# A change to a kernel

A Trainium2 kernel in raw Bass. Each change is traced through the code before it is run; then its result is given, and at the end why.

## The inputs

From the reference program:

~~~python
kernel_name = 'mk_gnn_resnorm_d1_gnn_r8_120e50'
_drawn_inputs = setup_inputs
def setup_inputs(seed: int=0):
    np.random.seed(seed)
    _w = jnp.asarray
    def _rec_inputs():
        import jax
        import jax.numpy as jnp
        _gk = jax.random.key(seed)
        x = -0.000202 + 1 * jax.random.normal(jax.random.fold_in(_gk, 1), (6250, 128), jnp.float32)
        src = jax.random.randint(jax.random.fold_in(_gk, 2), (100000,), 0, 6250, jnp.int32)
        dst = jnp.minimum((6250 * jax.random.uniform(jax.random.fold_in(_gk, 3), (100000,)) ** 2.0).astype(jnp.int32), 49999)
        _o = jnp.argsort(dst, stable=True)
        src = src[_o]
        dst = dst[_o]
        edge_attr_128 = -8.16379e-05 + 0.999858 * jax.random.normal(jax.random.fold_in(_gk, 12), (100000, 128), jnp.float32)
        return (x, src, dst, edge_attr_128)
    x, src, dst, edge_attr_128 = _rec_inputs()
    def _L0_gnn_setup():
        import jax, jax.numpy as jnp
        import numpy as np
        N, E, D = (6250, 100000, 128)
        SLOPE = 0.2
        key = jax.random.key(seed)
        ks = jax.random.split(key, 8)
        x = jax.random.normal(ks[0], (N, D), dtype=jnp.float32)
        alpha = jax.random.normal(ks[1], (E, D), dtype=jnp.float32)
        Wl = jax.random.normal(ks[2], (D, D), dtype=jnp.float32) / np.sqrt(D).astype(np.float32)
        bl = jax.random.normal(ks[3], (D,), dtype=jnp.float32) * 0.01
        Wr = jax.random.normal(ks[4], (D, D), dtype=jnp.float32) / np.sqrt(D).astype(np.float32)
        br = jax.random.normal(ks[5], (D,), dtype=jnp.float32) * 0.01
        src = jax.random.randint(ks[6], (E,), 0, N, dtype=jnp.int64)
        dst = jax.random.randint(ks[7], (E,), 0, N, dtype=jnp.int64)
        return {'x': x, 'alpha': alpha, 'Wl': Wl, 'bl': bl, 'Wr': Wr, 'br': br, 'src': src, 'dst': dst}
    _L0_gnn_all = _L0_gnn_setup()
    _L0_gnn_in = {k: v for k, v in _L0_gnn_all.items() if k in ('Wl', 'bl', 'Wr', 'br')}
    del _L0_gnn_all
    return {'x': x, 'src': src, 'dst': dst, 'edge_attr_128': edge_attr_128, 'L0_gnn_Wl': _L0_gnn_in['Wl'], 'L0_gnn_bl': _L0_gnn_in['bl'], 'L0_gnn_Wr': _L0_gnn_in['Wr'], 'L0_gnn_br': _L0_gnn_in['br']}
def setup_inputs(seed=0):
    import zlib
    import numpy as np
    out = dict(_drawn_inputs(seed))
    spreads = {}
    factors = {'L0_gnn_bl': 8.0, 'L0_gnn_br': 8.0}
    for name, (base, spread) in spreads.items():
        noise = np.random.default_rng([zlib.crc32(name.encode()), seed]).standard_normal(out[name].shape)
        drawn = base * np.exp(spread * noise) if base else spread * noise
        out[name] = jnp.asarray(drawn.astype(out[name].dtype))
    for name, factor in factors.items():
        out[name] = (out[name] * factor).astype(out[name].dtype)
    return out
~~~

## The kernel

This version passes the check below. Parts that the changes do not touch are left out, as marked.

~~~python
def build_gnn_layer(nc, x, src, dst, edge_attr, w_left, b_left, w_right, b_right, out):
    from contextlib import ExitStack
    import concourse.bass as bass
    from concourse import mybir
    f32, i32, bf16 = mybir.dt.float32, mybir.dt.int32, mybir.dt.bfloat16
    ALU = mybir.AluOpType
    ACT = mybir.ActivationFunctionType
    EngineType = mybir.EngineType
    P = 128
    N, D = x.shape
    E = src.shape[0]
    BLOCKS = -(-N // P)
    ROWS_LAST = N - (BLOCKS - 1) * P
    WIDE = 4
    CHUNKS = -(-E // (8 * P)) * 8
    SHORT = CHUNKS * P - E
    CR, SR = CHUNKS // 8, SHORT // 8
    SPLIT = SHORT * (P - 1)
    PAIRS = CHUNKS + BLOCKS - 1
    STEPS = PAIRS // WIDE
    PR = PAIRS // 8
    GE = WIDE * P
    ROW = 2 * D
    SLOTS = 8
    ATTRS = 5
    LINES = 5
    EDGES = 8
    FIRST = 6
    FRONT = 16
    BIG = 1.0e38
    SLOPE = 0.2
    EPS = 1.0e-5
    TINY = 1.0e-15
    FAR = 16384.0
    CW = 2 * P + 1
    CH = 7
    QUAD = 4
    EARLY = 3
    SHARED = 8
    MOST = 4
    QUADS = -(-BLOCKS // QUAD)
    ACC = (BLOCKS + WIDE - 1) * P
    SPARE = ACC
    RECIP = [STEPS - 7, STEPS - 5, STEPS - 4, STEPS - 3, STEPS - 2, STEPS - 1, STEPS]
    READY = [(CH * (c + 1) + CHUNKS - 2) // WIDE for c in range(CH)]
    assert all(a > b for a, b in zip(RECIP, READY))
    assert D == P and SHORT % 8 == 0 and PAIRS % 8 == 0 and BLOCKS % CH == 0
    assert CR <= P and PR <= P and ROWS_LAST < P and SPLIT + (CHUNKS - SHORT) * P == E
    rows_dram = nc.dram_tensor("gather_rows", [N, ROW], f32, kind="Internal").ap()
    chunk_dram = nc.dram_tensor("chunk_rows", [CHUNKS, CW], i32, kind="Internal").ap()
    line_dram = nc.dram_tensor("step_lines", [STEPS, 5 * GE], bf16, kind="Internal").ap()
    ctx = ExitStack()
    with ctx:
        def sb(name, shape, dt=f32):
            return ctx.enter_context(nc.sbuf_tensor(name, shape, dt))
        def pb(name, shape=(P, 512), dt=f32):
            return ctx.enter_context(nc.psum_tensor(name, list(shape), dt))
        def sem(name):
            return ctx.enter_context(nc.semaphore(name))
        right = sb("right", [P, BLOCKS, 3, D], bf16)
        right_f = right[:, :, :, :].rearrange("p b h d -> p (b h d)")
        recip = right_f[:, 0:2 * BLOCKS * D].bitcast(f32)
        xT_all = right_f[:, BLOCKS * D:3 * BLOCKS * D].bitcast(f32).rearrange("p (b d) -> p b d", b=BLOCKS)
        acc = sb("acc", [P, 2, ACC + 4])
        table = acc[:, :, :].rearrange("p c n -> p (c n)")[:, 0:BLOCKS * ROW].rearrange("p (b c) -> p b c", b=BLOCKS)
        x_all, left_all = table[:, :, 0:D], table[:, :, D:ROW]
        attr = sb("attr", [P, ATTRS, WIDE, D])
        line = sb("line", [P, LINES, GE + 2], bf16)
        edge = sb("edge", [P, EDGES, GE], bf16)
        nodeT = sb("nodeT", [P, P], bf16)
        xg = sb("xg", [P, SLOTS, WIDE, ROW])
        srcT = sb("srcT", [P, PAIRS], i32)
        onehot = sb("onehot", [P, 3, WIDE, P])
# ... lines 74 to 76 left out
        B = sb("B", [P, 3, GE])
# ... lines 78 to 100 left out
        both = sb("both", [P, 1, D])
# ... lines 102 to 138 left out
        ps_x = [ps_z, ps_F]
        ps_left = [ps_sT, ps_u[0]]
        ps_right = [ps_u[1][:, :], ps_q[:, :], ps_w[:, 0, :], ps_w[:, 1, :]]
        ps_wT = ps_q
        ps_count = ps_w
        ps_col = ps_w[:, 1, 400:408]
        ps_t = [ps_z, ps_F]
        ps_y = [(ps_u[0][:, :], ps_u[1][:, :]), (ps_sT[:, :], ps_q[:, :]),
                (ps_z[:, :], ps_F[:, :]), (ps_w[:, 0, :], ps_w[:, 1, :])]
        c_set = sem("c_set"); c_id = sem("c_id"); c_iota = sem("c_iota"); c_done = sem("c_done"); node_ok = sem("node_ok"); p_in = sem("p_in"); none_ok = sem("none_ok")
        w_in_s = sem("w_in_s"); b_in_s = sem("b_in_s"); x_in = [sem(f"x_in{i}") for i in range(CH)]
        chunks_out = sem("chunks_out"); hits_ok = sem("hits_ok");
        col_ps = sem("col_ps"); at_ok = sem("at_ok"); pair_in = sem("pair_in"); srcf_ok = sem("srcf_ok")
        rel_ok = sem("rel_ok"); sq_ok = sem("sq_ok"); high_ok = sem("high_ok"); t_ps = sem("t_ps"); src_sb = sem("src_sb"); lines_ok = sem("lines_ok")
        lines_out = sem("lines_out"); more_out = sem("more_out"); step_ok = sem("step_ok"); step_in = sem("step_in")
        right_ps = sem("right_ps"); r_ok = sem("r_ok"); rv_ok = sem("rv_ok"); zero_ok = sem("zero_ok"); edge_set = sem("edge_set"); wT_ps = sem("wT_ps"); wT_sb = sem("wT_sb")
        xT_ps = sem("xT_ps"); xT_sb = sem("xT_sb"); h_ps = sem("h_ps"); left_ok = sem("left_ok"); high_r = sem("high_r"); mid_ps = sem("mid_ps"); mid_r = sem("mid_r"); low_ps = sem("low_ps"); bias_ok = sem("bias_ok"); edge_ok = sem("edge_ok");
        rows_out = [sem(f"rows_out{i}") for i in range(QUADS)]; dv = sem("dv"); const_ok = sem("const_ok")
        spare_ok = sem("spare_ok")
        attr_in = [sem(f"attr_in{i}") for i in range(ATTRS)]
        line_in = [sem(f"line_in{i}") for i in range(LINES)]
        edge_in = [sem(f"edge_in{i}") for i in range(EDGES)]
        rows_in = [sem(f"rows_in{i}") for i in range(SLOTS)]
        q_ps = sem("q_ps"); qT_ps = sem("qT_ps"); oh_ok = sem("oh_ok"); ohT_ok = sem("ohT_ok")
        u_ps = sem("u_ps"); v_ok = sem("v_ok"); s_ok = sem("s_ok"); sT_ps = sem("sT_ps")
        F_ok = sem("F_ok"); B_ok = sem("B_ok"); z_ok = sem("z_ok"); gap_ok = sem("gap_ok"); fixed = sem("fixed"); had_ok = sem("had_ok")
        z_ps = sem("z_ps"); e_ok = sem("e_ok"); e2_ok = sem("e2_ok"); factor_ok = sem("factor_ok"); msg_ok = sem("msg_ok")
        sums_ps = sem("sums_ps"); kept = sem("kept"); rest_ok = sem("rest_ok")
        xf_in = [sem(f"xf_in{i}") for i in range(CH)]
        ratio_ok = sem("ratio_ok"); recip_ok = sem("recip_ok"); near_ok = sem("near_ok"); log_ok = sem("log_ok"); yv_ok = sem("yv_ok"); o_ps = sem("o_ps"); shift_ok = sem("shift_ok")
        stats_ok = sem("stats_ok"); rstd_ok = sem("rstd_ok"); y_ok = sem("y_ok"); var_ok = sem("var_ok"); logs_ok = sem("logs_ok")
        out_s = [sem("out_s0"), sem("out_s1")]
        xf = [xg[:, c, :, :].rearrange("p i d -> p (i d)")[:, 0:CH * D]
              .rearrange("p (b d) -> p b d", b=CH) for c in range(CH)]
        SURE = "the tables are counted on the chip from dst, whose values are nodes"
        def regs(engine, at, tops):
            loaded = nc.values_load_multi_w_load_instructions(
                at, engines=[engine], min_val=0, max_val=max(tops), skip_runtime_bounds_check_because=SURE)[1]
            return [nc.s_assert_within(a, min_val=0, max_val=b, skip_runtime_bounds_check_because=SURE)
                    for a, b in zip(loaded, tops)]
        LAST = (SPARE, BLOCKS * P, P, BLOCKS * P)
        def has(k):
            return 0 <= k < STEPS
        block = ctx.enter_context(nc.Block())
        @block.sync
        def _(sp):
            sp.dma_start(w_in[:, 0, :], w_left).then_inc(w_in_s, 16)
            sp.dma_start(w_in[:, 1, :], w_right).then_inc(w_in_s, 16)
            for c in range(CH):
                b0, b1 = c * CH, min((c + 1) * CH, BLOCKS - 1)
                if c == 1:
                    sp.wait_ge(p_in, 80)
                if c == CH - 1:
                    sp.wait_ge(c_set, 1)
                    sp.dma_start(x_all[0:ROWS_LAST, BLOCKS - 1, :], x[(BLOCKS - 1) * P:N, :])\
                        .then_inc(x_in[c], 16)
                sp.dma_start(x_all[:, b0:b1, :],
                             x[b0 * P:b1 * P, :].rearrange("(b p) d -> p b d", p=P)).then_inc(x_in[c], 16)
                if c == 0:
                    for h, b_in in ((0, b_left), (1, b_right)):
                        sp.dma_start(bias[:, h, :], b_in.rearrange("(a n) -> a n", a=1).broadcast_to([P, D])).then_inc(b_in_s, 16)
                if c == 1:
                    sp.dma_start(chunk_dram[0:SHORT, 0:P], bass.AP(src.tensor, 0, [[P - 1, SHORT], [1, P]])).then_inc(chunks_out, 16)
                    sp.dma_start(chunk_dram[SHORT:CHUNKS, 0:P], src[SPLIT:E].rearrange("(c e) -> c e", e=P)).then_inc(chunks_out, 16)
                    sp.dma_start(chunk_dram[1:SHORT, P:CW], bass.AP(dst.tensor, P - 2, [[P - 1, SHORT - 1], [1, P + 1]]))\
                        .then_inc(chunks_out, 16)
                    sp.dma_start(chunk_dram[SHORT:CHUNKS, P:CW], bass.AP(dst.tensor, SPLIT - 1, [[P, CHUNKS - SHORT], [1, P + 1]]))\
                        .then_inc(chunks_out, 16)
                    sp.dma_start(chunk_dram[0:1, P + 1:CW], dst[0:P].rearrange("(a e) -> a e", a=1)).then_inc(chunks_out, 16)
                    sp.wait_ge(none_ok, 1)
                    sp.dma_start(chunk_dram[0:1, P:P + 1], none[:, :]).then_inc(chunks_out, 16)
            last128 = (BLOCKS - 1) * P
            for q in range(QUADS):
                sp.wait_ge(left_ok, q + 1)
                b0, b1 = q * QUAD, min((q + 1) * QUAD, BLOCKS - 1)
                if q == QUADS - 1:
                    sp.dma_start(rows_dram[last128:N, :], table[0:ROWS_LAST, BLOCKS - 1, :]).then_inc(rows_out[q], 16)
                else:
                    sp.dma_start(rows_dram[b0 * P:b1 * P, :].rearrange("(b p) c -> p b c", p=P),
                                 table[:, b0:b1, :]).then_inc(rows_out[q], 16)
            sp.wait_ge(step_ok, 1)
            for i, row in ((0, 0), (3, 96)):
                sp.dma_start(step_t[row:row + 1, :].rearrange("a (p c) -> a p c", p=PR),
                             step_i[:, i, :, :].rearrange("p s c -> p (s c)")).then_inc(step_in, 16)
            sp.wait_ge(zero_ok, 1)
            sp.dma_start(step_pe[32:33, 0:STEPS, 0:4].rearrange("a (p s) c -> a p s c", s=2), step_i[:, 1, :, :]).then_inc(step_in, 16)
            sp.dma_start(step_pe[32:33, 4:STEPS + 4, 4:8].rearrange("a (p s) c -> a p s c", s=2), step_i[:, 2, :, :])\
                .then_inc(step_in, 16)
            sp.wait_ge(step_in, 64)
            def attr_of(k):
                first = regs(EngineType.SP, step_t[0:1, 4 * k:4 * k + 4], (E - P,) * 4)
                if k >= ATTRS:
                    sp.wait_ge(v_ok, k - ATTRS + 1)
                for i in range(WIDE):
                    sp.dma_start(attr[:, k % ATTRS, i, :], edge_attr[bass.ds(first[i], P), :])\
                        .then_inc(attr_in[k % ATTRS], 16)
            def edge_of(k):
                if k >= EDGES:
                    sp.wait_ge(q_ps, k - EDGES + 1)
                    sp.wait_ge(qT_ps, k - EDGES + 1)
                if k < FIRST:
                    sp.dma_start(edge[2:6, k, :], lines[k // 2:k // 2 + 1, k % 2, 1:5, :]).then_inc(edge_in[k], 16)
                else:
                    sp.dma_start(edge[2:6, k % EDGES, :], line_dram[k:k + 1, GE:5 * GE].rearrange("a (r e) -> (a r) e", r=4))\
                        .then_inc(edge_in[k % EDGES], 16)
            def line_of(k):
                if k >= LINES:
                    sp.wait_ge(B_ok, k - LINES + 1)
                sp.dma_start(line[:, k % LINES, 0:GE], line_dram[k:k + 1, 0:GE].broadcast_to([P, GE]))\
                    .then_inc(line_in[k % LINES], 16)
# ... lines 249 to 269 left out
            for c in range(CH):
                b0, b1 = c * CH, min((c + 1) * CH, BLOCKS - 1)
                sp.wait_ge(msg_ok, STEPS - SLOTS + 1 + c)
                if c == CH - 1:
                    sp.dma_start(xf[c][0:ROWS_LAST, CH - 1, :], x[(BLOCKS - 1) * P:N, :]).then_inc(xf_in[c], 16)
                sp.dma_start(xf[c][:, 0:b1 - b0, :],
                             x[b0 * P:b1 * P, :].rearrange("(b p) d -> p b d", p=P)).then_inc(xf_in[c], 16)
            for c in range(CH):
                b0, b1 = c * CH, min((c + 1) * CH, BLOCKS - 1)
                sp.wait_ge(y_ok, c + 1)
                sp.wait_ge(yv_ok, c + 1)
                if c == CH - 1:
                    sp.dma_start(out[(BLOCKS - 1) * P:N, :], y[0:ROWS_LAST, c % 2, CH - 1, :])\
                        .then_inc(out_s[c % 2], 16)
                sp.dma_start(out[b0 * P:b1 * P, :].rearrange("(b p) d -> p b d", p=P),
                             y[:, c % 2, 0:b1 - b0, :]).then_inc(out_s[c % 2], 16)
            sp.wait_ge(out_s[0], 16 * 5)
            sp.wait_ge(out_s[1], 16 * 3)
        @block.gpsimd
        def _(pool):
            nc.gpsimd.memset(ident[:, :], 0.0).then_inc(c_id, 1)
            nc.gpsimd.iota(iota_i, [[1, 8], [8, PR]], base=0, channel_multiplier=0).then_inc(c_iota, 1)
            nc.gpsimd.iota(eight_i[:, :], [[1, 8]], base=0, channel_multiplier=8).then_inc(c_iota, 1)
            pool.wait_ge(c_id, 1)
            nc.gpsimd.affine_select(out=ident[:, :], in_=ident[:, :], compare_op=ALU.not_equal, fill=1.0,
                                    base=0, pattern=[[-1, P]], channel_multiplier=1).then_inc(c_id, 1)
            nc.gpsimd.memset(x_all[:, BLOCKS - 1, :], 0.0).then_inc(c_set, 1)
            nc.gpsimd.memset(edge[:, :, :], 1.0).then_inc(edge_set, 1)
            pool.wait_ge(c_id, 2)
            n_c = [0]
            def after(ins):
                n_c[0] += 1
                ins.then_inc(c_done, 1)
                pool.wait_ge(c_done, n_c[0])
            G = nc.gpsimd
            G.tensor_scalar(minus[:, :], ident[:, :], -1.0, None, ALU.mult).then_inc(c_set, 1)
            after(G.iota(iota_p[:, :], [[1, P]], base=0, channel_multiplier=0))
            after(G.tensor_copy(iota_n[:, :], iota_p[:, :]))
            after(G.tensor_tensor(n2[:, :], iota_n[:, :], iota_n[:, :], ALU.mult))
            after(G.tensor_copy(node_h[:, :], n2[:, :]))
            after(G.tensor_tensor(n2[:, :], n2[:, :], node_h[:, :], ALU.subtract))
            after(G.tensor_scalar(total[:, :], node_h[:, :], ident[:, 0:1], None, ALU.mult))
            for j, source in ((1, n2), (2, iota_n)):
                after(G.tensor_scalar(n_part[:, :], source[:, :], ident[:, j:j + 1], None, ALU.mult))
                after(G.tensor_tensor(total[:, :], total[:, :], n_part[:, :], ALU.add))
            after(G.tensor_tensor(node_c[:, :], ident[:, 3:4], ident[:, 4:5], ALU.add))
            G.tensor_scalar(nodeT[:, :], total[:, :], node_c[:, 0:1], None, ALU.add).then_inc(node_ok, 1)
            G.tensor_scalar(node[:, :], total[:, :], node_c[:, 0:1], ident[:, 5:6], ALU.add, ALU.add).then_inc(node_ok, 1)
            pool.wait_ge(c_set, 2)
            G.tensor_copy(minus_b[:, :], minus[:, :]).then_inc(node_ok, 1)
            pool.wait_ge(chunks_out, 96)
            pool.wait_ge(at_ok, 1)
            for t in range(8):
                pool.indirect_dma_start(
                    out=pair_i[:, t, :], out_offset=None, in_=chunk_dram,
                    in_offset=bass.IndirectOffsetOnAxis(ap=chunk_at[:, t:t + 1], axis=0),
                ).then_inc(pair_in, 16)
            pool.wait_ge(src_sb, 2)
            for q in range(QUADS):
                pool.wait_ge(rows_out[q], 16)
            for k in range(STEPS):
                if k == 5:
                    pool.wait_ge(lines_out, 16)
                    pool.wait_ge(more_out, 16)
                    for i in range(FIRST):
                        pool.wait_ge(edge_in[i], 16)
                if k >= SLOTS:
                    pool.wait_ge(msg_ok, k - SLOTS + 1)
                for i in range(WIDE):
                    pool.indirect_dma_start(
                        out=xg[:, k % SLOTS, i, :], out_offset=None, in_=rows_dram,
                        in_offset=bass.IndirectOffsetOnAxis(ap=srcT[:, k * WIDE + i:k * WIDE + i + 1], axis=0),
                    ).then_inc(rows_in[k % SLOTS], 16)
            for c in range(CH):
                cols = slice(c * CH * P, (c + 1) * CH * P)
                pool.wait_ge(recip_ok, c + 1)
                G.tensor_tensor(acc[:, 1, cols], acc[:, 1, cols], recip[:, cols], ALU.mult).then_inc(near_ok, 1)
                G.tensor_tensor(acc[:, 0, cols], acc[:, 0, cols], recip[:, cols], ALU.mult).then_inc(near_ok, 1)
        @block.tensor
        def _(pe):
            pe.wait_ge(c_id, 2)
            pe.wait_ge(c_set, 1)
            pe.wait_ge(w_in_s, 32)
            for h in range(2):
                nc.tensor.transpose(ps_wT[:, h * D:(h + 1) * D], w_in[:, h, :], ident[:, :]).then_inc(wT_ps, 1)
            def flip(q):
                blocks = range(q * QUAD, min((q + 1) * QUAD, BLOCKS))
                c = blocks[-1] // CH
                pe.wait_ge(x_in[c], 16 + 16 * (c == CH - 1))
                if q >= 2:
                    pe.wait_ge(xT_sb, q - 1)
                for b in blocks:
                    last = nc.tensor.transpose(ps_x[q % 2][:, (b % QUAD) * P:(b % QUAD + 1) * P],
                                               x_all[:, b, :], ident[:, :])
                last.then_inc(xT_ps, 1)
            def left(q):
                pe.wait_ge(xT_sb, q + 1)
                if q >= 2:
                    pe.wait_ge(left_ok, q - 1)
                n = min(QUAD, BLOCKS - q * QUAD)
                for i in range(n):
                    last = nc.tensor.matmul(ps_left[q % 2][:, i * D:(i + 1) * D], xT_all[:, q * QUAD + i, :],
                                            wT[:, 0:D], start=(i == 0), stop=(i == n - 1), skip_group_check=True)
                last.then_inc(h_ps, 1)
            def right_of(q):
                if q == 1:
                    pe.wait_ge(wT_sb, 1)
                if q == 3:
                    pe.wait_ge(at_ok, 1)
                if 4 <= q < 4 + SHARED:
                    pe.wait_ge(r_ok, q - 3)
                if q >= 4 + SHARED:
                    pe.wait_ge(rv_ok, q - 3 - SHARED)
                n = min(QUAD, BLOCKS - q * QUAD)
                for i in range(n):
                    last = nc.tensor.matmul(ps_right[q % 4][:, i * D:(i + 1) * D], xT_all[:, q * QUAD + i, :],
                                            wT[:, D:2 * D], start=(i == 0), stop=False, skip_group_check=True)
                last.then_inc(right_ps, 1)
            def less(q, h):
                if h == 0:
                    pe.wait_ge(high_r, q + 1)
                else:
                    pe.wait_ge(mid_r, q + 1)
                n = min(QUAD, BLOCKS - q * QUAD)
                nc.tensor.matmul(ps_right[q % 4][:, 0:n * D], minus_b[:, :], right[:, q * QUAD:q * QUAD + n, h, :],
                                 start=False, stop=(h == 1), skip_group_check=True).then_inc(mid_ps if h == 0 else low_ps, 1)
            def rights(t):
                if t < QUADS:
                    right_of(t)
                if 0 <= t - 1 < QUADS:
                    less(t - 1, 0)
                if 0 <= t - 2 < QUADS:
                    less(t - 2, 1)
            def across(tile, t0, bank):
                for t in range(4):
                    last = nc.tensor.transpose(bank[:, t * PR:(t + 1) * PR], tile[:, t0 + t, :], ident[0:PR, 0:PR])
                last.then_inc(t_ps, 1)
            flip(0)
            flip(1)
            pe.wait_ge(wT_sb, 1)
            for q in range(QUADS):
# ... lines 411 to 413 left out
                if q == 2:
                    pe.wait_ge(hits_ok, 8)
                    for t in range(8):
                        last = nc.tensor.matmul(ps_col[0:PR, t:t + 1], hits[:, 1, t * PR:(t + 1) * PR], ones_b[0:CR, 0:1],
                                                start=(t == 0), stop=(t == 7), skip_group_check=True)
                    last.then_inc(col_ps, 1)
            pe.wait_ge(xT_sb, QUADS)
            pe.wait_ge(srcf_ok, 1)
            across(src_f, 0, ps_t[0])
# ... lines 423 to 425 left out
            rights(1)
            for t in range(2, QUADS + 2):
                rights(t)
            pe.wait_ge(left_ok, QUADS)
            pe.wait_ge(r_ok, SHARED)
            pe.wait_ge(rv_ok, QUADS - SHARED)
            pe.wait_ge(edge_ok, 1)
            pe.wait_ge(src_sb, 2)
            pe.wait_ge(spare_ok, 1)
            pe.wait_ge(step_in, 64)
            pe.wait_ge(c_set, 2)
            def opening(c):
                pe.wait_ge(xf_in[c], 16 + 16 * (c == CH - 1))
                if c == 0:
                    pe.wait_ge(v_ok, STEPS)
                if c == 1:
                    pe.wait_ge(z_ok, STEPS)
                    pe.wait_ge(oh_ok, STEPS)
                if c == 2:
                    pe.wait_ge(msg_ok, STEPS)
                if c == 3:
                    pe.wait_ge(kept, STEPS)
                if c >= 4:
                    pe.wait_ge(y_ok, c - 3)
                    pe.wait_ge(yv_ok, c - 3)
                for bank, b0, n in zip(ps_y[c % 4], (0, QUAD), (QUAD, CH - QUAD)):
                    nc.tensor.matmul(bank[:, 0:n * D], ident[:, :], xf[c][:, b0:b0 + n, :], start=True, stop=False)
            def products(c):
                pe.wait_ge(ratio_ok, c + 1)
                for bank, b0, n in zip(ps_y[c % 4], (0, QUAD), (QUAD, CH - QUAD)):
                    for i in range(n):
                        at = (c * CH + b0 + i) * P
                        last = nc.tensor.matmul(bank[:, i * D:(i + 1) * D], acc[:, 1, at:at + P],
                                                minus[:, :], start=False, stop=(i == n - 1))
                last.then_inc(o_ps, 1)
            def body(k):
                if has(k + 3) or has(k - 1):
                    numbers = regs(EngineType.PE, step_pe[32:33, k + 3, :], (BLOCKS - 1,) * 4 + ((WIDE - 1) * P,) * 4)
                    at, place = numbers[0:4], numbers[4:8]
                if has(k + 1):
# ... lines 466 to 468 left out
                    for i in range(WIDE):
                        last = nc.tensor.transpose(ps_sT[:, i * P:(i + 1) * P], s[:, (k + 1) % 2, i, :], ident[:, :])
                    last.then_inc(sT_ps, 1)
                if has(k + 3):
                    u, j = ps_u[(k + 3) % 2], (k + 3) % SLOTS
# ... lines 474 to 478 left out
                    for i in range(WIDE):
                        for h in range(3):
                            last = nc.tensor.matmul(u[:, i * D:(i + 1) * D], onehotT[:, (k + 3) % 2, i * P:(i + 1) * P],
                                                    right[:, bass.ds(at[i], 1), h, :].rearrange("p a d -> p (a d)"),
                                                    start=False, stop=(i == WIDE - 1 and h == 2))
                    last.then_inc(u_ps, 1)
                if has(k + 4):
                    j = (k + 4) % EDGES
# ... lines 487 to 489 left out
                    elif k >= -3:
                        pe.wait_ge(ohT_ok, k + 4)
                    nc.tensor.matmul(ps_q[:, :], nodeT[:, :], edge[:, j, :], start=True, stop=True).then_inc(qT_ps, 1)
                if has(k):
                    pe.wait_ge(z_ok, k + 1)
                    if k >= 1:
                        pe.wait_ge(msg_ok, k)
                    for i in range(WIDE):
                        last = nc.tensor.transpose(ps_z[:, i * D:(i + 1) * D], z[:, k % 2, i * P:(i + 1) * P], ident[:, :])
                    last.then_inc(z_ps, 1)
                if has(k - 1):
                    if k == STEPS:
# ... lines 502 to 507 left out
                    for c in range(2):
                        for i in range(WIDE):
                            columns = ps_w[:, c, 0:P] if i == 0 else ps_w[:, c, bass.ds(place[i], P)]
                            last = nc.tensor.matmul(columns, ex[:, (k - 1) % 2, c, i, :], onehot[:, (k - 1) % 3, i, :],
                                                    start=(i == 0), stop=(i == WIDE - 1), skip_group_check=True)
                    last.then_inc(sums_ps, 1)
                if has(k + 1):
                    j = (k + 1) % EDGES
                    pe.wait_ge(ohT_ok, min(k + 5, STEPS))
                    if k >= 0 and not has(k + 4):
                        pe.wait_ge(oh_ok, k + 1)
                    for i in range(WIDE):
                        last = nc.tensor.matmul(ps_q[:, i * P:(i + 1) * P], edge[:, j, i * P:(i + 1) * P], node[:, :],
                                                start=(i == 0), stop=(i == WIDE - 1), skip_group_check=True)
                    last.then_inc(q_ps, 1)
                if k == STEPS - 2:
                    opening(0)
# ... lines 525 to 531 left out
        def _(act):
            for r0, r1 in ((1, 33), (33, SR)):
                act.dma_start(dst_rows[r0:r1, :, 0:P - 1], bass.AP(dst.tensor, 8 * r0 * (P - 1) - 1,
                                                                  [[8 * (P - 1), r1 - r0], [P - 1, 8], [1, P - 1]]))\
                    .then_inc(p_in, 16)
            for r0, r1 in ((SR, SR + 48), (SR + 48, CR)):
                act.dma_start(dst_rows[r0:r1, :, :].rearrange("p j e -> p (j e)"),
                              bass.AP(dst.tensor, SPLIT + 8 * P * (r0 - SR) - 1, [[8 * P, r1 - r0], [1, 8 * P]]))\
                    .then_inc(p_in, 16)
            act.dma_start(dst_rows[0:1, 1:8, 0:P - 1], bass.AP(dst.tensor, P - 2, [[1, 1], [P - 1, 7], [1, P - 1]]))\
                .then_inc(p_in, 16)
            nc.scalar.preload_act_table_set("natural_log_exp_and_others")
            act.wait_ge(wT_ps, 2)
            nc.scalar.activation(wT, ps_wT[:, 0:2 * D], ACT.Copy).then_inc(wT_sb, 1)
            def turned(q):
                n = min(QUAD, BLOCKS - q * QUAD)
                act.wait_ge(xT_ps, q + 1)
                nc.scalar.activation(xT_all[:, q * QUAD:q * QUAD + n, :],
                                     ps_x[q % 2][:, 0:n * P].rearrange("p (i n) -> p i n", i=n),
                                     ACT.Copy).then_inc(xT_sb, 1)
            def piece(q, h):
                n = min(QUAD, BLOCKS - q * QUAD)
                if h == 0:
                    act.wait_ge(right_ps, q + 1)
                elif h == 1:
                    act.wait_ge(mid_ps, q + 1)
                else:
                    act.wait_ge(low_ps, q + 1)
                nc.scalar.activation(right[:, q * QUAD:q * QUAD + n, h, :],
                                     ps_right[q % 4][:, 0:n * D].rearrange("p (i d) -> p i d", i=n), ACT.Copy)\
                    .then_inc((high_r, mid_r, r_ok)[h], 1)
            def pieces(t):
                if t < QUADS:
                    piece(t, 0)
                if 0 <= t - 1 < QUADS:
                    piece(t - 1, 1)
                if 0 <= t - 2 < SHARED:
                    piece(t - 2, 2)
# ... lines 570 to 636 left out
                                         scale=factor[:, k % 2:k % 2 + 1]).then_inc(had_ok, 1)
            def recips(c):
                cols = slice(c * CH * P, (c + 1) * CH * P)
                nc.scalar.activation(recip[:, cols], acc[:, 0, cols], ACT.Ln, bias=tiny[:, 0:1]).then_inc(log_ok, 1)
                act.wait_ge(log_ok, c + 1)
                nc.scalar.activation(recip[:, cols], recip[:, cols], ACT.Exp, scale=-1.0).then_inc(recip_ok, 1)
            act.wait_ge(step_in, 64)
            act.wait_ge(const_ok, 1)
            act.wait_ge(spare_ok, 1)
            for q in range(QUADS):
                act.wait_ge(rows_out[q], 16)
            for k in range(-4, STEPS + 1):
                body(k)
                for c in range(CH):
                    if RECIP[c] == k:
                        act.wait_ge(u_ps, min(k + 2, STEPS))
                        act.wait_ge(kept, k)
                        recips(c)
            for c in range(CH):
# ... lines 656 to 668 left out
                for b in range(MOST):
                    last = nc.scalar.activation(y[:, c % 2, b, :], ps_y[c % 4][b // QUAD][:, (b % QUAD) * D:(b % QUAD + 1) * D],
                                                ACT.Identity, bias=shift[:, c % 2, b:b + 1], scale=rstd[:, c % 2, b:b + 1])
                last.then_inc(y_ok, 1)
        @block.vector
        def _(dve):
            n_dv = [0]
            def chained(ins):
                n_dv[0] += 1
                ins.then_inc(dv, 1)
                dve.wait_ge(dv, n_dv[0])
            V = nc.vector
            V.memset(none[:, :], -1).then_inc(none_ok, 1)
            V.memset(eps[:, :], EPS)
            V.memset(tiny[:, :], TINY)
            V.memset(ones[:, :], 1.0)
            V.memset(ones_b[:, :], 1.0)
            V.memset(dst_rows[0:1, 0:1, 0:1], -1)
            V.memset(line[:, :, GE:GE + 2], 0.0).then_inc(const_ok, 1)
            dve.wait_ge(const_ok, 1)
            dve.wait_ge(c_iota, 2)
            V.tensor_copy(eight_f[:, :], eight_i[:, :])
            chained(V.tensor_copy(iota_f, iota_i))
            def block_of(dest, i_tile, source, parts):
                chained(V.tensor_scalar(i_tile[0:parts, 0, :], source, 0, None, ALU.max))
                chained(V.tensor_scalar(i_tile[0:parts, 1, :], i_tile[0:parts, 0, :], 7, None, ALU.arith_shift_right))
                chained(V.tensor_copy(dest, i_tile[0:parts, 1, :]))
            row = lambda i: small[:, i, :]
            def left(q):
                n = min(QUAD, BLOCKS - q * QUAD)
                dve.wait_ge(h_ps, q + 1)
                if q == 0:
                    dve.wait_ge(b_in_s, 32)
                    V.tensor_tensor(both[:, 0, :], bias[:, 0, :], bias[:, 1, :], ALU.add).then_inc(bias_ok, 1)
                    dve.wait_ge(bias_ok, 1)
                V.tensor_tensor(left_all[:, q * QUAD:q * QUAD + n, :], ps_left[q % 2][:, 0:n * D].rearrange("p (i d) -> p i d", i=n),
                                both[:, :, :].broadcast_to([P, n, D]), ALU.add).then_inc(left_ok, 1)
# ... lines 706 to 767 left out
            chained(V.tensor_tensor(rel2, dst_f, first128[:, :, None].broadcast_to([PR, 8, P]), ALU.subtract))
            V.tensor_scalar(rel2, rel2, -1.0, float(P), ALU.max, ALU.min).then_inc(rel_ok, 1)
            dve.wait_ge(rel_ok, 1)
            V.tensor_tensor(sq, halves(rel2), halves(rel2), ALU.mult).then_inc(sq_ok, 1)
            V.tensor_scalar(lines[:, :, 0, :], halves(diff), -BIG, None, ALU.mult).then_inc(lines_ok, 1)
            dve.wait_ge(high_ok, 2)
            V.tensor_tensor(lines[:, :, 3, :], sq, lines[:, :, 2, :], ALU.subtract).then_inc(lines_ok, 1)
            for q in range(SHARED, QUADS):
                n = min(QUAD, BLOCKS - q * QUAD)
                dve.wait_ge(low_ps, q + 1)
                V.tensor_copy(right[:, q * QUAD:q * QUAD + n, 2, :], ps_right[q % 4][:, 0:n * D].rearrange("p (i d) -> p i d", i=n))\
                    .then_inc(rv_ok, 1)
            dve.wait_ge(edge_ok, 1)
            dve.wait_ge(step_in, 64)
            for q in range(QUADS):
                dve.wait_ge(rows_out[q], 16)
            V.memset(acc[:, :, SPARE:SPARE + 4], 0.0).then_inc(spare_ok, 1)
            dve.wait_ge(spare_ok, 1)
            def ratio(c):
                cols = slice(c * CH * P, (c + 1) * CH * P)
                dve.wait_ge(near_ok, 2 * c + 2)
                V.scalar_tensor_tensor(out=acc[:, 1, cols], in0=acc[:, 0, cols], scalar=-2.0, in1=acc[:, 1, cols],
                                       op0=ALU.add, op1=ALU.mult).then_inc(ratio_ok, 1)
            def body(k):
# ... lines 792 to 832 left out
            def shifted(c):
                dve.wait_ge(rstd_ok, c + 1)
                if c >= 2:
                    dve.wait_ge(y_ok, c - 1)
                    dve.wait_ge(yv_ok, c - 1)
                V.scalar_tensor_tensor(out=shift[:, c % 2, :], in0=mv[:, c % 2, :, 0], scalar=-1.0,
                                       in1=rstd[:, c % 2, :], op0=ALU.mult, op1=ALU.mult).then_inc(shift_ok, 1)
            def some(c):
                dve.wait_ge(shift_ok, c + 1)
                if c >= 2:
                    dve.wait_ge(out_s[c % 2], 16 * (c // 2))
                for b in range(MOST, CH):
                    last = V.tensor_scalar(y[:, c % 2, b, :], ps_y[c % 4][b // QUAD][:, (b % QUAD) * D:(b % QUAD + 1) * D],
                                           rstd[:, c % 2, b:b + 1], shift[:, c % 2, b:b + 1], ALU.mult, ALU.add)
                last.then_inc(yv_ok, 1)
            for c in range(CH):
                dve.wait_ge(o_ps, c + 1)
                if c >= 1:
                    dve.wait_ge(var_ok, c)
                for b in range(CH):
                    last = V.bn_stats(stats[:, b, :], ps_y[c % 4][b // QUAD][:, (b % QUAD) * D:(b % QUAD + 1) * D])
                last.then_inc(stats_ok, 1)
                if c + EARLY < CH:
                    ratio(c + EARLY)
# ... lines 857 to 862 left out
                for b in range(CH):
                    last = V.bn_aggr(mv[:, c % 2, b, :], stats[:, b, :])
                last.then_inc(var_ok, 1)
                if c >= 1:
                    some(c - 1)
            shifted(CH - 1)
            some(CH - 1)
_OUTS = [((6250, 128), "float32")]
def kernel(x, src, dst, edge_attr_128, L0_gnn_Wl, L0_gnn_bl, L0_gnn_Wr, L0_gnn_br):
# ... lines 872 to 879 left out
    args = [nc.dram_tensor(n, a.shape, mybir.dt.from_np(a.dtype), kind="ExternalInput").ap()
            for n, a in arrays.items()]
    out = nc.dram_tensor("out", (6250, 128), mybir.dt.float32, kind="ExternalOutput").ap()
# ... lines 883 to 886 left out
~~~

## The check

Each version is built for the chip and then run in the instruction-level simulator with its race detector on. The run must end, and the outputs must be finite and agree with the reference within bounds. A version can fail by a data race, a semaphore race, a deadlock, NaN or inf, wrong values, a read of memory that it has not written, or a refusal by the build. The simulator fills memory that was never written with NaN and refuses most reads of bytes that still belong to an earlier tile.

## Change 1, to the kernel above

~~~diff
--- before.py
+++ after.py
@@ -11,6 +11,8 @@
     E = src.shape[0]
     BLOCKS = -(-N // P)
     ROWS_LAST = N - (BLOCKS - 1) * P
+    FULL = N // BLOCKS
+    TAIL = N - FULL * BLOCKS
     WIDE = 4
     CHUNKS = -(-E // (8 * P)) * 8
     SHORT = CHUNKS * P - E
@@ -44,6 +46,7 @@
     RECIP = [STEPS - 7, STEPS - 5, STEPS - 4, STEPS - 3, STEPS - 2, STEPS - 1, STEPS]
     READY = [(CH * (c + 1) + CHUNKS - 2) // WIDE for c in range(CH)]
     assert all(a > b for a, b in zip(RECIP, READY))
+    assert FULL == P - 1 and 0 < TAIL < BLOCKS
     assert D == P and SHORT % 8 == 0 and PAIRS % 8 == 0 and BLOCKS % CH == 0
     assert CR <= P and PR <= P and ROWS_LAST < P and SPLIT + (CHUNKS - SHORT) * P == E
     rows_dram = nc.dram_tensor("gather_rows", [N, ROW], f32, kind="Internal").ap()
@@ -61,6 +64,7 @@
         right_f = right[:, :, :, :].rearrange("p b h d -> p (b h d)")
         recip = right_f[:, 0:2 * BLOCKS * D].bitcast(f32)
         xT_all = right_f[:, BLOCKS * D:3 * BLOCKS * D].bitcast(f32).rearrange("p (b d) -> p b d", b=BLOCKS)
+        by_lane = xT_all.rearrange("f b n -> f (b n)").rearrange("f (p b) -> f b p", b=BLOCKS)
         acc = sb("acc", [P, 2, ACC + 4])
         table = acc[:, :, :].rearrange("p c n -> p (c n)")[:, 0:BLOCKS * ROW].rearrange("p (b c) -> p b c", b=BLOCKS)
         x_all, left_all = table[:, :, 0:D], table[:, :, D:ROW]
@@ -146,7 +150,7 @@
         ps_y = [(ps_u[0][:, :], ps_u[1][:, :]), (ps_sT[:, :], ps_q[:, :]),
                 (ps_z[:, :], ps_F[:, :]), (ps_w[:, 0, :], ps_w[:, 1, :])]
         c_set = sem("c_set"); c_id = sem("c_id"); c_iota = sem("c_iota"); c_done = sem("c_done"); node_ok = sem("node_ok"); p_in = sem("p_in"); none_ok = sem("none_ok")
-        w_in_s = sem("w_in_s"); b_in_s = sem("b_in_s"); x_in = [sem(f"x_in{i}") for i in range(CH)]
+        w_in_s = sem("w_in_s"); x_tail = sem("x_tail"); tail_out = sem("tail_out"); b_in_s = sem("b_in_s"); x_in = [sem(f"x_in{i}") for i in range(CH)]
         chunks_out = sem("chunks_out"); hits_ok = sem("hits_ok");
         col_ps = sem("col_ps"); at_ok = sem("at_ok"); pair_in = sem("pair_in"); srcf_ok = sem("srcf_ok")
         rel_ok = sem("rel_ok"); sq_ok = sem("sq_ok"); high_ok = sem("high_ok"); t_ps = sem("t_ps"); src_sb = sem("src_sb"); lines_ok = sem("lines_ok")
@@ -184,16 +188,15 @@
         def _(sp):
             sp.dma_start(w_in[:, 0, :], w_left).then_inc(w_in_s, 16)
             sp.dma_start(w_in[:, 1, :], w_right).then_inc(w_in_s, 16)
+            nodes = x[0:FULL * BLOCKS, :].rearrange("(p b) d -> p b d", b=BLOCKS)
             for c in range(CH):
-                b0, b1 = c * CH, min((c + 1) * CH, BLOCKS - 1)
-                if c == 1:
+                b0, b1 = c * CH, (c + 1) * CH
+                if c == 2:
                     sp.wait_ge(p_in, 80)
-                if c == CH - 1:
+                if c == 0:
                     sp.wait_ge(c_set, 1)
-                    sp.dma_start(x_all[0:ROWS_LAST, BLOCKS - 1, :], x[(BLOCKS - 1) * P:N, :])\
-                        .then_inc(x_in[c], 16)
-                sp.dma_start(x_all[:, b0:b1, :],
-                             x[b0 * P:b1 * P, :].rearrange("(b p) d -> p b d", p=P)).then_inc(x_in[c], 16)
+                    sp.dma_start(x_all[FULL:P, 0:TAIL, :], x[FULL * BLOCKS:N, :].rearrange("(a b) d -> a b d", a=1)).then_inc(x_tail, 16)
+                sp.dma_start(x_all[0:FULL, b0:b1, :], nodes[:, b0:b1, :]).then_inc(x_in[c], 16)
                 if c == 0:
                     for h, b_in in ((0, b_left), (1, b_right)):
                         sp.dma_start(bias[:, h, :], b_in.rearrange("(a n) -> a n", a=1).broadcast_to([P, D])).then_inc(b_in_s, 16)
@@ -207,15 +210,14 @@
                     sp.dma_start(chunk_dram[0:1, P + 1:CW], dst[0:P].rearrange("(a e) -> a e", a=1)).then_inc(chunks_out, 16)
                     sp.wait_ge(none_ok, 1)
                     sp.dma_start(chunk_dram[0:1, P:P + 1], none[:, :]).then_inc(chunks_out, 16)
-            last128 = (BLOCKS - 1) * P
+            rows = rows_dram[0:FULL * BLOCKS, :].rearrange("(p b) c -> p b c", b=BLOCKS)
             for q in range(QUADS):
                 sp.wait_ge(left_ok, q + 1)
-                b0, b1 = q * QUAD, min((q + 1) * QUAD, BLOCKS - 1)
-                if q == QUADS - 1:
-                    sp.dma_start(rows_dram[last128:N, :], table[0:ROWS_LAST, BLOCKS - 1, :]).then_inc(rows_out[q], 16)
-                else:
-                    sp.dma_start(rows_dram[b0 * P:b1 * P, :].rearrange("(b p) c -> p b c", p=P),
-                                 table[:, b0:b1, :]).then_inc(rows_out[q], 16)
+                b0, b1 = q * QUAD, min((q + 1) * QUAD, BLOCKS)
+                sp.dma_start(rows[:, b0:b1, :], table[0:FULL, b0:b1, :]).then_inc(rows_out[q], 16)
+                if b0 < TAIL <= b1:
+                    sp.dma_start(rows_dram[FULL * BLOCKS:N, :].rearrange("(a b) c -> a b c", a=1), table[FULL:P, 0:TAIL, :])\
+                        .then_inc(tail_out, 16)
             sp.wait_ge(step_ok, 1)
             for i, row in ((0, 0), (3, 96)):
                 sp.dma_start(step_t[row:row + 1, :].rearrange("a (p c) -> a p c", p=PR),
@@ -293,7 +295,7 @@
             pool.wait_ge(c_id, 1)
             nc.gpsimd.affine_select(out=ident[:, :], in_=ident[:, :], compare_op=ALU.not_equal, fill=1.0,
                                     base=0, pattern=[[-1, P]], channel_multiplier=1).then_inc(c_id, 1)
-            nc.gpsimd.memset(x_all[:, BLOCKS - 1, :], 0.0).then_inc(c_set, 1)
+            nc.gpsimd.memset(x_all[P - 32:P, TAIL:BLOCKS, :], 0.0).then_inc(c_set, 1)
             nc.gpsimd.memset(edge[:, :, :], 1.0).then_inc(edge_set, 1)
             pool.wait_ge(c_id, 2)
             n_c = [0]
@@ -325,6 +327,7 @@
                     in_offset=bass.IndirectOffsetOnAxis(ap=chunk_at[:, t:t + 1], axis=0),
                 ).then_inc(pair_in, 16)
             pool.wait_ge(src_sb, 2)
+            pool.wait_ge(tail_out, 16)
             for q in range(QUADS):
                 pool.wait_ge(rows_out[q], 16)
             for k in range(STEPS):
@@ -355,7 +358,8 @@
             def flip(q):
                 blocks = range(q * QUAD, min((q + 1) * QUAD, BLOCKS))
                 c = blocks[-1] // CH
-                pe.wait_ge(x_in[c], 16 + 16 * (c == CH - 1))
+                pe.wait_ge(x_tail, 16)
+                pe.wait_ge(x_in[c], 16)
                 if q >= 2:
                     pe.wait_ge(xT_sb, q - 1)
                 for b in blocks:
@@ -368,7 +372,7 @@
                     pe.wait_ge(left_ok, q - 1)
                 n = min(QUAD, BLOCKS - q * QUAD)
                 for i in range(n):
-                    last = nc.tensor.matmul(ps_left[q % 2][:, i * D:(i + 1) * D], xT_all[:, q * QUAD + i, :],
+                    last = nc.tensor.matmul(ps_left[q % 2][:, i * D:(i + 1) * D], by_lane[:, q * QUAD + i, :],
                                             wT[:, 0:D], start=(i == 0), stop=(i == n - 1), skip_group_check=True)
                 last.then_inc(h_ps, 1)
             def right_of(q):
@@ -546,7 +550,7 @@
             def turned(q):
                 n = min(QUAD, BLOCKS - q * QUAD)
                 act.wait_ge(xT_ps, q + 1)
-                nc.scalar.activation(xT_all[:, q * QUAD:q * QUAD + n, :],
+                nc.scalar.activation(by_lane[:, q * QUAD:q * QUAD + n, :],
                                      ps_x[q % 2][:, 0:n * P].rearrange("p (i n) -> p i n", i=n),
                                      ACT.Copy).then_inc(xT_sb, 1)
             def piece(q, h):
@@ -643,6 +647,7 @@
             act.wait_ge(step_in, 64)
             act.wait_ge(const_ok, 1)
             act.wait_ge(spare_ok, 1)
+            act.wait_ge(tail_out, 16)
             for q in range(QUADS):
                 act.wait_ge(rows_out[q], 16)
             for k in range(-4, STEPS + 1):
@@ -779,6 +784,7 @@
                     .then_inc(rv_ok, 1)
             dve.wait_ge(edge_ok, 1)
             dve.wait_ge(step_in, 64)
+            dve.wait_ge(tail_out, 16)
             for q in range(QUADS):
                 dve.wait_ge(rows_out[q], 16)
             V.memset(acc[:, :, SPARE:SPARE + 4], 0.0).then_inc(spare_ok, 1)
~~~

### Trace

1. Hunks in order.
- `FULL`, `TAIL` and an assert are new.
- `by_lane` is a new strided view of `xT_all` (bytes of `right`).
- Semaphores `x_tail` and `tail_out` are new.
- SP loads: node n goes to partition n // 49, block n % 49; the tail goes to partition 127; the `c_set` wait moves to c = 0, the `p_in` wait to c = 2.
- SP stores to `rows_dram` use the new layout, plus one tail store on `tail_out`.
- The Pool memset now covers `x_all[96:128, TAIL:BLOCKS, :]`.
- Pool, ACT and DVE gain `wait_ge(tail_out, 16)`.
- PE `flip` waits on `x_tail` and `x_in[c] >= 16`; PE `left` reads `by_lane`.
- ACT `turned` writes `by_lane`.

2. Constants. BLOCKS = 49, FULL = 6250 // 49 = 127, 127 × 49 = 6223, TAIL = 27. The assert holds: 127 = P − 1 and 0 < 27 < 49. QUADS = 13, CH = 7.

3. Coverage of `x_all`. The loads for c = 0..6 write partitions 0..126, blocks 0–6, 7–13, up to 42–48. The tail load writes partition 127, blocks 0..26, from rows 6223..6249, shape [1, 27, 128] on both sides. The memset writes partitions 96..127, blocks 27..48, so partition 127 is whole. It starts on a 32-partition boundary. Is the memset ordered before the loads that overwrite partitions 96..126? `sp.wait_ge(c_set, 1)` stands before the first load. A second Pool instruction (`minus`) also increments `c_set`; the first increment in Pool's program is the memset, and the same threshold was waited on with the same two producers before. No new increment is added.

4. `flip(q)`. Each `x_in[c]` now has one DMA, so 16 is its full count. q = 0: blocks 0..3, c = 0. q = 1: blocks 4..7, c = 1, with c = 0 already waited. q = 3: 12..15, c = 2. q = 12: block 48, c = 6. c rises by at most one per quad, so every chunk is waited. The memset bytes reach PE through `pe.wait_ge(c_set, 1)` and through SP's wait before the loads. `x_tail` has one DMA and one threshold.

5. The moved `p_in` wait. It now follows the c = 1 load and the `chunk_dram` copies. Those read `src`, `dst` and `none` and write `chunk_dram`; the `p_in` DMAs write `dst_rows`. `x_all` lies in `acc`. The allocation of `dst_rows` is left out; in the printed lines the two sets share no buffer that either writes, and the c = 0 load was already ahead of this wait.

6. `by_lane` indices. The flat column of `xT_all` is split as (p b) with b = 49, so `by_lane[f, b, p]` is column 49p + b, the node number. `turned(q)` copies the transposes of blocks 4q..4q+3 into columns 49p + b: the right places. Columns 6250..6271 (p = 127, b = 27..48) get the zeros. `xT_all[:, b', :]` is then nodes 128b'..128b'+127 in natural order, as `right_of` needs. Dim 0 is still the partition, and the later steps (1 and 49 fp32 elements) stay inside the row and fit 16 bits. `left(q)` reads `by_lane[:, b, :]` as the stationary operand with step 49; output partition p is node 49p + b, which matches `table[p, b]`. Its wait `xT_sb >= q + 1` covers the same blocks that `turned(q)` wrote.

7. Does `right_of` now read before everything is written? Each `xT_all[:, b', :]` holds columns from all 13 `turned` calls. `pe.wait_ge(xT_sb, QUADS)` stands after the q loop, and the printed `rights(1)` and `rights(t)` follow it. Lines 411–413 (loop body) and 423–425 are left out; `rights(0)` is not printed. `pe.wait_ge(xT_sb, QUADS)` is in the unchanged code and closes every printed call.

8. Aliasing in `right`. `right[:, b, h, :]` takes bytes 768b..768b+767 per partition. `xT_all` starts at bf16 element 49 × 128, byte 12544; natural block b' takes 12544 + 512b' onward. `piece(q, h)` and the DVE copies overwrite blocks 4q..4q+3, up to byte 3072(q+1). Against `right_of`: it has consumed up to 12544 + 2048(q+1); at q = 11, 36864 < 37120, and at q = 12 both end at 37632. This is unchanged, since the natural layout is kept.

9. The same overwrite against `left`. Before, `left(q)` read one contiguous range; now it reads columns across all of `xT_all`. The first overlap is `piece(4, 0)`: block 16 ends h = 0 at 12544, block 17 starts at 13056, inside `xT_all`. It waits `right_ps >= 5`, incremented by the last matmul of `right_of(4)`, which PE issues in the `for t in range(2, QUADS + 2)` loop after the whole q loop. The Trainium skill, "TensorE: Matmul & The Clock Gate", states that matmuls start and end in program order, so every `left` matmul of the q loop has finished by then. The later pieces wait on later PE increments. Against `turned`: PE's wait on `xT_sb >= 13` precedes that increment.

10. Could `turned(q+1)` writing collide with `left(q)` reading? They interleave in the same address span but touch different columns (b mod 49 differs), so no byte is shared. A detector that goes by bounding range would flag it; the Trainium skill does not say how the detector treats strided patterns.

11. Stores. q = 0: blocks 0..3; q = 6: 24..27; q = 12: 48..48, each after `left_ok >= q + 1`, partitions 0..126, to rows 49p + b. One DMA per `rows_out[q]`, threshold 16. The tail condition `b0 < 27 <= b1` holds only at q = 6 (24 < 27 ≤ 28); q = 5 has b1 = 24, q = 7 has b0 = 28. At that point `left_ok >= 7` covers blocks 0..27, so `table[127, 0:27, :]` is written in both halves. Rows 0..6222 and 6223..6249 cover all N, each once.

12. Readers and later writers of those bytes. Pool's gathers from `rows_dram` follow `tail_out` and all `rows_out`. ACT and DVE, which later write `acc` over `table`, wait on `tail_out` before their main loops, and DVE before the `SPARE` memset. Pool's writes to `acc` come later in its program. PE writes only PSUM. The tail store needs only `left_ok >= 7`, which depends on nothing behind these waits, so no cycle forms.

13. Descriptors. A 127-partition DMA issued from SP, as here, runs on one engine according to the Trainium skill, "DMA: Bandwidth & Descriptors", with a limit of 65,535 descriptors. Loads need 127 × 7 = 889 runs, stores at most 127 × 4 = 508. Slow but legal. The closing `xf` loads and `out` stores use natural order, matching `acc` columns, and are untouched.

14. Weighing. Layout, coverage and counts agree in every printed place. The riskiest new access is the read of `xT_all` in `right_of`, now fed by all 13 `turned` calls and closed by `pe.wait_ge(xT_sb, QUADS)`; next is the overwrite by `piece(4, 0)`, closed by `right_ps`. Remaining doubt lies in the strided fp32 stationary operand and the interleaved accesses of step 10. The forecast is a pass.

Verdict before the run: it passes the check (chance of passing: 77 in 100).

### Result

The version failed with a data race.

~~~text
RaceCondition: Serialization hazard (Pool instruction with Q7 core 6 writing SBUF partitions 96-111 then Pool instruction with Q7 core 0 writing SBUF partitions 96-111): the earlier instruction is Pool instruction #9 and engine Pool is only synchronized with Pool instructions through #5 when the current instruction issues; two Q7 cores both reading, or both writing, the same 16 SBUF partitions at the same time can corrupt data and hang the Pool engine (seen on trn2 hardware). Make the Pool engine wait for the earlier instruction's completion before it issues the current one.
Earlier instruction:
I-7413 :  PL TensorScalarAffineSelect out=[dt.float32@ident_set:[[128, 128], [1, 128]]] in=[R[Pool_val_1065353216_7414], dt.float32@ident_set:[[128, 128], [1, 128]]] base=0 pattern=[[-1, 128]] channel_multiplier=1 compare_op=AluOpType.not_equal fill_value=nan  update:S[c_id]++1
Current instruction:
I-7416 :  PL Memset out=[dt.float32@acc_set+1285632:[[13320, 32], [256, 22], [1, 128]]] mode=Const constant=0  update:S[c_set]++1
~~~

## Trying a fix

The message names two Pool writes of SBUF partitions 96-111. The earlier, instruction #9, is the `affine_select` into `ident[:, :]`; the current one is the memset of `x_all` (32 partitions, 22 blocks of 128). Pool's wait on `c_id` >= 1 only synchronizes it through #5, and `c_id` >= 2 is awaited after both memsets. Cores are counted from the operand's start partition: `ident` starts at 0, so core 6 serves 96-111, while `x_all[P - 32:P, ...]` starts at 96, so core 0 serves them. The change set this off by moving the start from 0 to 96. The next memset, of `edge[:, :, :]`, starts at 0 and would meet the same mismatch. Matching cores or two waits would repair it. Starting this memset at partition 0 cures both neighbours at once; SP's `c_set` wait already precedes every load over the added partitions.

~~~diff
--- before.py
+++ after.py
@@ -296,5 +296,5 @@
             nc.gpsimd.affine_select(out=ident[:, :], in_=ident[:, :], compare_op=ALU.not_equal, fill=1.0,
                                     base=0, pattern=[[-1, P]], channel_multiplier=1).then_inc(c_id, 1)
-            nc.gpsimd.memset(x_all[P - 32:P, TAIL:BLOCKS, :], 0.0).then_inc(c_set, 1)
+            nc.gpsimd.memset(x_all[:, TAIL:BLOCKS, :], 0.0).then_inc(c_set, 1)
             nc.gpsimd.memset(edge[:, :, :], 1.0).then_inc(edge_set, 1)
             pool.wait_ge(c_id, 2)
~~~

All printed Pool compute operands now start at partition 0, so each core keeps its own 16 partitions and its own order. Partitions 0 to 126 of blocks 27 to 48 are zeroed before SP passes `c_set` and loads them; partition 127 keeps its zeros. No count or allocation changes. What may still show is a fault hidden behind this early stop, mainly in the strided `by_lane` accesses of `turned` and `left`. A pass is likelier than not. Chance of passing: 79 in 100.

The patched version passed the check.

The run confirms that starting the memset at partition 0 cures the reported mismatch with no added wait; it was not run on a chip. The new layout and `by_lane` stay. Given up is the narrow range: the memset covers 128 partitions instead of 32, and SP's loads overwrite 0 to 126. That `edge[:, :, :]` would have conflicted was never run alone. The forecast's "All printed Pool compute operands now start at partition 0" rests on left-out definitions, that of `iota_i` among them.

## Why change 1 failed

The deciding rule comes from the message: two Q7 cores must not both write, or both read, the same 16 partitions at once, even where the two tensors share no byte. Before the change the memset, of `x_all[:, BLOCKS - 1, :]`, began at partition 0 like the Pool writes around it, so each group of 16 partitions stayed with one core and that core's own order kept the writes apart. The message reports corruption and hangs on trn2.

The trace in hindsight. Step 3 went wrong. It said of the memset "It starts on a 32-partition boundary" and then checked only its order against SP's loads, leaning on "the same two producers before". No step looked at the memset's neighbours on Pool. The trace assumed that a new partition range changes only which bytes are written.

In the failing version the range stands between two Pool writes that span all 128 partitions, with no wait on either side. The Trainium skill, "GPSIMD Engine Reference", warns that consecutive Pool instructions are no barrier between Q7 cores, with a read of what another core wrote as its example. The write-against-write rule is the message's.

The layout and count reasoning of steps 2, 6, 8 and 11 holds. The doubts of steps 10 and 14 concern `by_lane`, which the patched version keeps, so the simulator did not object to it. Step 14 went wrong in its ranking and its forecast: the access that failed was the memset, which it did not weigh.

To carry over. When a change moves the start partition of an operand of a GpSimd compute instruction, count the cores from the new start and compare them with those of the Pool compute instructions before and after it that touch the same partitions, even in different tensors. Where another core serves the same 16 partitions and both instructions read, or both write, them, a completion wait or an explicit drain must stand between the two; where the cores match, as when both operands start at the same partition, this hazard does not arise.
